# Hand-scheduled Bass kernel for a whole sandwich block: attention, top-2 expert FFN and four layer norms, pipelined over sixteen batches

A Trainium2 kernel in raw Bass, reviewed for correctness before it was run.

## The reference

~~~python
import numpy as np
import jax
import jax.numpy as jnp
def _softmax(x, axis=-1):
    return jax.nn.softmax(x, axis=axis)
def _gelu(x):
    return jax.nn.gelu(x, approximate=True)
def _silu(x):
    return jax.nn.silu(x)
def _sigmoid(x):
    return jax.nn.sigmoid(x)
def _layernorm(x, axis=-1, eps=1e-05):
    m = jnp.mean(x, axis=axis, keepdims=True)
    v = jnp.var(x, axis=axis, keepdims=True)
    return (x - m) / jnp.sqrt(v + eps)
def _scatter_add(tgt, idx, src, axis=0):
    return tgt.at[idx].add(src)
def _segment_sum(src, seg, n):
    return jax.ops.segment_sum(src, seg, n)
kernel_name = 'mk_sandwich_d1_jaxref_r8_6673c6'
def setup_inputs(seed: int=0):
    np.random.seed(seed)
    _w = jnp.asarray
    def _L0_attn_setup():
        import jax, jax.numpy as jnp
        import numpy as np
        N_FILTERS = 128
        N_HEADS = 16
        key = jax.random.key(seed)
        k1, k2, k3 = jax.random.split(key, 3)
        x = jax.random.normal(k1, (8, 128, N_FILTERS), dtype=jnp.float32)
        w_qkv = jax.random.normal(k2, (N_FILTERS, N_FILTERS * 3), dtype=jnp.float32) * (0.02 / N_FILTERS) ** 0.5
        w_out = jax.random.normal(k3, (N_FILTERS, N_FILTERS), dtype=jnp.float32) * (0.02 / N_FILTERS) ** 0.5
        return {'x': x, 'w_qkv': w_qkv, 'w_out': w_out}
    _L0_attn_in = _L0_attn_setup()
    def _L0_ffn_setup():
        import jax, jax.numpy as jnp
        import numpy as np
        B, S, D = (2, 128, 128)
        E, K, F, FS = (8, 2, 64, 128)
        key = jax.random.key(seed)
        ks = jax.random.split(key, 9)
        s = lambda k, shape, fan: jax.random.normal(k, shape, jnp.float32) * fan ** (-0.5)
        return {'x': jax.random.normal(ks[0], (B, S, D), jnp.float32), 'Wr': s(ks[1], (D, E), D), 'Wg': s(ks[2], (E, D, F), D), 'Wu': s(ks[3], (E, D, F), D), 'Wd': s(ks[4], (E, F, D), F), 'Sg': s(ks[5], (D, FS), D), 'Su': s(ks[6], (D, FS), D), 'Sd': s(ks[7], (FS, D), FS), 'expert_bias': jnp.zeros((E,), jnp.float32)}
    _L0_ffn_in = _L0_ffn_setup()
    _d = {'L0_attn_x': _L0_attn_in['x'], 'L0_attn_w_qkv': _L0_attn_in['w_qkv'], 'L0_attn_w_out': _L0_attn_in['w_out'], 'L0_ffn_Wr': _L0_ffn_in['Wr'], 'L0_ffn_Wg': _L0_ffn_in['Wg'], 'L0_ffn_Wu': _L0_ffn_in['Wu'], 'L0_ffn_Wd': _L0_ffn_in['Wd'], 'L0_ffn_Sg': _L0_ffn_in['Sg'], 'L0_ffn_Su': _L0_ffn_in['Su'], 'L0_ffn_Sd': _L0_ffn_in['Sd'], 'L0_ffn_expert_bias': _L0_ffn_in['expert_bias']}
    _x0 = _d['L0_attn_x']
    _d['L0_attn_x'] = jax.random.normal(jax.random.fold_in(jax.random.key(seed), 1), (16, 256, 128), dtype=_x0.dtype)
    del _x0
    return _d
def reference(L0_attn_x, L0_attn_w_qkv, L0_attn_w_out, L0_ffn_Wr, L0_ffn_Wg, L0_ffn_Wu, L0_ffn_Wd, L0_ffn_Sg, L0_ffn_Su, L0_ffn_Sd, L0_ffn_expert_bias):
    def _L0_attn_ref(x, w_qkv, w_out):
        import jax, jax.numpy as jnp
        import numpy as np
        N_FILTERS = 128
        N_HEADS = 16
        b, n, c = x.shape
        h = N_HEADS
        d = c // h
        qkv = jnp.einsum('bnc,ce->bne', x, w_qkv)
        q, k, v = jnp.split(qkv, 3, axis=-1)
        to_heads = lambda t: t.reshape(b, n, h, d).transpose(0, 2, 1, 3)
        q, k, v = (to_heads(q), to_heads(k), to_heads(v))
        scale = jnp.sqrt(jnp.asarray(c, jnp.float32))
        attn = jnp.einsum('bhnd,bhmd->bhnm', q, k) / scale
        attn = jax.nn.softmax(attn, axis=-1)
        out = jnp.einsum('bhnm,bhmd->bhnd', attn, v)
        out = out.transpose(0, 2, 1, 3).reshape(b, n, c)
        return jnp.einsum('bnc,co->bno', out, w_out)
    def _L0_ffn_ref(x, Wr, Wg, Wu, Wd, Sg, Su, Sd, expert_bias):
        import jax, jax.numpy as jnp
        import numpy as np
        B, S, D = (2, 128, 128)
        E, K, F, FS = (8, 2, 64, 128)
        b, s, d = x.shape
        xf = x.reshape(-1, d)
        T = xf.shape[0]
        logits = xf @ Wr + expert_bias
        top_v, top_i = jax.lax.top_k(logits, K)
        probs = jax.nn.softmax(top_v, axis=-1)
        rw = jnp.zeros_like(logits).at[jnp.arange(T)[:, None], top_i].set(probs)
        gate = jnp.einsum('td,edf->tef', xf, Wg)
        up = jnp.einsum('td,edf->tef', xf, Wu)
        h = jax.nn.silu(gate) * up
        eo = jnp.einsum('tef,efd->ted', h, Wd)
        out = jnp.einsum('te,ted->td', rw, eo)
        out = out + jax.nn.silu(xf @ Sg) * (xf @ Su) @ Sd
        return out.reshape(b, s, d)
    x = L0_attn_x
    x = x + _layernorm(_L0_attn_ref(_layernorm(x, axis=-1), L0_attn_w_qkv, L0_attn_w_out), axis=-1)
    x = x + _layernorm(_L0_ffn_ref(_layernorm(x, axis=-1), L0_ffn_Wr, L0_ffn_Wg, L0_ffn_Wu, L0_ffn_Wd, L0_ffn_Sg, L0_ffn_Su, L0_ffn_Sd, L0_ffn_expert_bias), axis=-1)
    return x
_drawn_inputs = setup_inputs
def setup_inputs(seed=0):
    import zlib
    import numpy as np
    out = dict(_drawn_inputs(seed))
    spreads = {'L0_ffn_expert_bias': (0.0, 0.1)}
    factors = {}
    for name, (base, spread) in spreads.items():
        noise = np.random.default_rng([zlib.crc32(name.encode()), seed]).standard_normal(out[name].shape)
        drawn = base * np.exp(spread * noise) if base else spread * noise
        out[name] = jnp.asarray(drawn.astype(out[name].dtype))
    for name, factor in factors.items():
        out[name] = (out[name] * factor).astype(out[name].dtype)
    return out
~~~

## The kernel

A first version; none has passed the check yet.

The kernel runs the whole layer in one launch, with five engine programs written slot by slot from the `WHEN` table and batches overlapped up to five steps deep. Scores are computed in bf16 from three-way splits of q and k stacked along the contraction. The row maximum is folded into the second score matmul as three extra rows. Softmax denominators come from ones columns in the V operand, and every hand-over between engines uses an explicit counting semaphore.

~~~python
from contextlib import ExitStack
import concourse.bass as bass
from concourse import mybir
F32 = mybir.dt.float32
BF16 = mybir.dt.bfloat16
U32 = mybir.dt.uint32
ALU = mybir.AluOpType
ACT = mybir.ActivationFunctionType
AX = mybir.AxisListType
P = 128
EPS = 1e-5
SLOTS = 16
RING = 3
DMA = 16
PARTS_Q = [(0, 3), (0, 2), (0, 1)]
PARTS_K = [(0, 3), (1, 2), (2, 1)]
ROWS = 48
ROWS_MAX = 51
CHUNKS = 5
ORDER = [4, 0, 1, 2, 3]
LAST_LAG = 5
WHEN = {
    "load_x": (0, 0), "stats1": (0, 2), "rstd1": (0, 2), "apply1": (0, 3), "xT": (0, 4),
    "xT_copy": (0, 4), "qk": (0, 5), "part1": (0, 5), "rest1": (0, 6), "part2": (0, 7),
    "part3": (0, 7), "spill": (0, 8), "stack": (0, 10), "v": (0, 13), "v_copy": (0, 14),
    "maxT": (2, 0), "max1": (2, 0), "max_rest": (2, 1), "max2": (2, 1), "max3": (2, 2),
    "max_spill": (2, 3), "max_stack": (2, 5),
    "pv_copy0": (3, 5), "pv_copy1": (3, 13), "pv_spill0": (3, 6), "pv_spill1": (3, 14),
    "pv_load": (4, 0), "recip": (4, 2), "norm": (4, 3), "proj": (4, 4), "load_x2": (4, 1),
    "stats2": (4, 5), "rstd2": (4, 5), "apply2": (4, 6), "add2": (4, 6),
    "stats3": (4, 7), "rstd3": (4, 7), "apply3": (4, 8), "x3T": (4, 9), "x3T_copy": (4, 9),
    "router": (4, 10), "top": (4, 10), "gate_exp": (4, 11), "gates": (4, 12), "weights": (4, 12),
    "wT": (4, 14), "wT_copy": (4, 15), "w_spill": (4, 15), "w_load": (5, 1),
    "gu0": (4, 10), "gu1": (4, 11), "gu2": (4, 12), "gu3": (4, 13), "gu4": (4, 14),
    "tanh0": (4, 10), "tanh1": (4, 11), "tanh2": (4, 12), "tanh3": (4, 13), "tanh4": (4, 14),
    "h0": (4, 11), "h1": (4, 12), "h2": (4, 13), "h3": (4, 14), "h4": (4, 15),
    "hw0": (5, 2), "hw1": (5, 2), "hw2": (5, 3), "hw3": (5, 3), "down": (5, 5),
    "stats4": (5, 6), "rstd4": (5, 6), "apply4": (5, 7), "add4": (5, 7), "store": (5, 8),
}
S2_SLOT = 8
PV_WHEN = [[(3, 1), (3, 2), (3, 3), (3, 4)], [(3, 9), (3, 10), (3, 11), (3, 12)]]
def head_of(k):
    return 8 * (k % 2) + k // 2
def sandwich(nc, x, w_qkv, w_out, Wr, Wg, Wu, Wd, Sg, Su, Sd, bias, out):
    NB, N, D = x.shape
    E, _, F = Wg.shape
    H = 16
    DH = D // H
    TT = N // P
    SCALE = float(D) ** -0.5
    STEPS = NB + LAST_LAG
    LOOP_FROM = LAST_LAG + 1
    LOOP_TO = LOOP_FROM + RING * ((NB - LOOP_FROM) // RING)
    assert D == P and N == 256 and 2 * F == P and E == 8 and H * DH == D and NB >= LOOP_TO
    with ExitStack() as ctx:
        def sb(name, shape, dt=F32):
            return ctx.enter_context(nc.sbuf_tensor(name, shape, dt))
        def psum(name, shape):
            return ctx.enter_context(nc.psum_tensor(name, shape, F32))
        def sem(name):
            return ctx.enter_context(nc.semaphore(name))
        wqkv_sb = sb("wqkv_sb", [P, 3 * D])
        wqk_sb = sb("wqk_sb", [P, 2, P])
        wout_sb = sb("wout_sb", [P, D])
        wr_sb = sb("wr_sb", [P, E])
        wg_sb = sb("wg_sb", [P, CHUNKS, P])
        wu_sb = sb("wu_sb", [P, CHUNKS, P])
        wd_sb = sb("wd_sb", [P, CHUNKS, D])
        bias_sb = sb("bias_sb", [P, TT, E])
        ident = sb("ident", [P, P])
        iota_i = sb("iota_i", [P, E], mybir.dt.int32)
        iota = sb("iota", [P, E])
        mhalf = sb("mhalf", [P, TT])
        x_sb = sb("x_sb", [P, TT, D])
        xn = sb("xn", [P, TT, D])
        xT = sb("xT", [P, N])
        parts = sb("parts", [P, 6, N], BF16)
        rest = sb("rest", [P, 2 * N])
        qs = [sb(f"qs{r}", [P, 8, N], BF16) for r in range(RING)]
        ks = [sb(f"ks{r}", [P, 8, N], BF16) for r in range(RING)]
        va = [sb(f"va{r}", [P, TT, H, 32]) for r in range(RING)]
        mx = sb("mx", [P, TT, H])
        mparts = sb("mparts", [H, 3, N], BF16)
        mrest = sb("mrest", [H, N])
        pr = sb("pr", [P, H, 2 * N])
        pv_sb = sb("pv_sb", [P, 2, N])
        oc = sb("oc", [P, N])
        den = sb("den", [P, N])
        rden = sb("rden", [P, N])
        on = sb("on", [P, N])
        st = {L: sb(f"st{L}", [P, TT, 6]) for L in (1, 2, 3, 4)}
        mv = {L: sb(f"mv{L}", [P, TT, 2]) for L in (1, 2, 3, 4)}
        vareps = {L: sb(f"vareps{L}", [P, TT]) for L in (1, 2, 3, 4)}
        rs = {L: sb(f"rs{L}", [P, TT]) for L in (1, 2, 3, 4)}
        x_res = sb("x_res", [P, TT, D])
        y2 = sb("y2", [P, TT, D])
        x2 = [sb(f"x2_{r}", [P, TT, D]) for r in range(RING)]
        x3 = sb("x3", [P, TT, D])
        x3T = sb("x3T", [P, N])
        y4 = sb("y4", [P, TT, D])
        x4 = sb("x4", [P, TT, D])
        lg = sb("lg", [P, TT, E])
        top_v = sb("top_v", [P, TT, 8])
        top_i = sb("top_i", [P, TT, 8], U32)
        top_f = sb("top_f", [P, TT, 2])
        gd = sb("gd", [P, TT])
        ge = sb("ge", [P, TT])
        g1 = sb("g1", [P, TT])
        gp = sb("gp", [P, 2, TT])
        wa = sb("wa", [P, 2, TT, E])
        rw = sb("rw", [P, TT, E])
        rwT = sb("rwT", [E, N])
        rwb = sb("rwb", [P, 4, N])
        th = sb("th", [P, 2, N])
        ha = sb("ha", [P, 2, N])
        hb = sb("hb", [P, CHUNKS, N])
        hw = sb("hw", [P, 4, N])
        s1p = [psum(f"s1p{n}", [P, TT, N]) for n in range(2)]
        s2p = [psum(f"s2p{n}", [P, TT, N]) for n in range(2)]
        pvp = psum("pvp", [P, 512])
        bank_a = psum("bank_a", [P, 512])
        bank_d = [psum(f"bank_d{n}", [P, 512]) for n in range(2)]
        qk_dram = [nc.dram_tensor(f"qk_dram{r}", [6, 2, DH, 8, N], BF16).ap() for r in range(RING)]
        max_dram = nc.dram_tensor("max_dram", [3, H, N], BF16).ap()
        pv_dram = nc.dram_tensor("pv_dram", [2, P, N], F32).ap()
        rw_dram = nc.dram_tensor("rw_dram", [E, N], F32).ap()
        names = """w_load x_load x_res_load qk_spilled qk_stacked max_spilled max_stacked pv_spilled pv_loaded
            rw_spilled rw_loaded stored consts iota_i_done zeroed ones_done wqk_done
            ln_x3T xT_done xT_copied qk_done part1_done rest1_done part2_done part3_done v_done v_copied
            s1_done max_done maxT_done max1_done max_rest_done max2_done max3_done
            s2_done exp_done pv_done pv_copied recip_done norm_done proj_done add2_done
            x3T_done x3T_copied router_done logits_done topv_done topi_done topf_done gd_done
            gexp_done g1_done gp1_done gp2_done wa_done rw_done wT_done wT_copied
            gu_done tanh_done ha_done h_done hw_done down_done add4_done""".split()
        S = {n: sem(n) for n in names}
        for L in (1, 2, 3, 4):
            for what in ("stats", "aggr", "vareps", "rstd", "applied"):
                S[f"{what}{L}"] = sem(f"{what}{L}")
        block = ctx.enter_context(nc.Block())
        def wait(eng, name, per, b, k=0):
            if isinstance(b, int):
                level = per * min(b, NB) + (k if b < NB else 0)
                if b < 0 or level <= 0:
                    return
                eng.wait_ge(S[name], level)
            else:
                eng.wait_ge(S[name], b * per + k if per != 1 else b + k)
        def steps(eng, slots):
            for i in range(LOOP_FROM):
                slots(i, i % RING)
            with eng.Fori(LOOP_FROM, LOOP_TO - RING + 1, RING) as i:
                for r in range(RING):
                    slots(i + r if r else i, (LOOP_FROM + r) % RING)
            for i in range(LOOP_TO, STEPS):
                slots(i, i % RING)
        def live(b):
            return not isinstance(b, int) or 0 <= b < NB
        def due(i, s, name):
            lag, slot = WHEN[name]
            return slot == s and live(i - lag)
        def lag(name):
            return WHEN[name][0]
        @block.sync
        def _(sp):
            sp.dma_start(wqkv_sb[:], w_qkv).then_inc(S["w_load"], DMA)
            def load_weights():
                sp.dma_start(wr_sb[:], Wr).then_inc(S["w_load"], DMA)
                sp.dma_start(wg_sb[:, 4, :], Sg).then_inc(S["w_load"], DMA)
                sp.dma_start(wu_sb[:, 4, :], Su).then_inc(S["w_load"], DMA)
                sp.dma_start(wd_sb[:, 4, :], Sd).then_inc(S["w_load"], DMA)
                for e2 in range(2):
                    es = slice(4 * e2, 4 * e2 + 4)
                    half = slice(F * e2, F * e2 + F)
                    sp.dma_start(wg_sb[:, 0:4, half], Wg[es].rearrange("c d f -> d c f")).then_inc(S["w_load"], DMA)
                    sp.dma_start(wu_sb[:, 0:4, half], Wu[es].rearrange("c d f -> d c f")).then_inc(S["w_load"], DMA)
                    sp.dma_start(wd_sb[half, 0:4, :], Wd[es].rearrange("c f d -> f c d")).then_inc(S["w_load"], DMA)
                for t in range(TT):
                    sp.dma_start(bias_sb[:, t, :], bias.rearrange("(a e) -> a e", a=1).broadcast_to([P, E])).then_inc(S["w_load"], DMA)
                for gj in range(8):
                    for u in range(2):
                        sp.dma_start(wout_sb[16 * gj + 8 * u:16 * gj + 8 * u + 8, :],
                                     w_out[64 * u + 8 * gj:64 * u + 8 * gj + 8, :]).then_inc(S["w_load"], DMA)
            def slots(i, r):
                for s in range(SLOTS):
                    if due(i, s, "load_x"):
                        b = i
                        wait(sp, "applied1", TT, b)
                        sp.dma_start(x_sb[:], x[b].rearrange("(t p) d -> p t d", p=P)).then_inc(S["x_load"], DMA)
                        if isinstance(i, int) and i == 0:
                            load_weights()
                    if due(i, s, "spill"):
                        b = i
                        wait(sp, "part2_done", 1, b, 1)
                        wait(sp, "part3_done", 1, b, 1)
                        wait(sp, "qk_stacked", 12 * DMA, b - 2)
                        sp.dma_start(qk_dram[r].rearrange("a u d x n -> (u d x) a n"), parts[:]).then_inc(S["qk_spilled"], DMA)
                    if due(i, s, "stack"):
                        b = i
                        wait(sp, "qk_spilled", DMA, b, DMA)
                        wait(sp, "s2_done", H, b - 2)
                        wait(sp, "qk_stacked", 12 * DMA, b)
                        for u in range(2):
                            row = 64 * u
                            for n in range(3):
                                first, count = PARTS_Q[n]
                                src = qk_dram[r][2 * first:2 * (first + count):2, u].rearrange("a d x n -> a d (x n)")
                                sp.dma_start(qs[r][row:row + 8 * count], src).then_inc(S["qk_stacked"], DMA)
                                first, count = PARTS_K[n]
                                src = qk_dram[r][2 * first + 1:2 * first + 2, u].rearrange("a d x n -> a d (x n)").broadcast_to([count, DH, 8 * N])
                                sp.dma_start(ks[r][row:row + 8 * count], src).then_inc(S["qk_stacked"], DMA)
                                row += 8 * count
                    if due(i, s, "max_spill"):
                        b = i - lag("max_spill")
                        wait(sp, "max2_done", 1, b, 1)
                        wait(sp, "max3_done", 1, b, 1)
                        wait(sp, "max_stacked", 2 * DMA, b)
                        sp.dma_start(max_dram.rearrange("a h n -> h a n"), mparts[:]).then_inc(S["max_spilled"], DMA)
                    if due(i, s, "max_stack"):
                        b = i - lag("max_stack")
                        wait(sp, "max_spilled", DMA, b, DMA)
                        wait(sp, "s2_done", H, b - 2)
                        q = qs[(r - lag("max_stack")) % RING]
                        for u in range(2):
                            sp.dma_start(q[64 * u + ROWS:64 * u + ROWS_MAX], max_dram[:, 8 * u:8 * u + 8, :]).then_inc(S["max_stacked"], DMA)
                    for g in range(2):
                        if due(i, s, f"pv_spill{g}"):
                            b = i - lag(f"pv_spill{g}")
                            wait(sp, "pv_copied", 2, b, g + 1)
                            wait(sp, "pv_loaded", 2 * DMA, b)
                            sp.dma_start(pv_dram[g], pv_sb[:, g, :]).then_inc(S["pv_spilled"], DMA)
                    if due(i, s, "pv_load"):
                        b = i - lag("pv_load")
                        wait(sp, "pv_spilled", 2 * DMA, b, 2 * DMA)
                        wait(sp, "norm_done", 1, b)
                        rows = pv_dram.rearrange("g (j k) n -> (g j) k n", k=32)
                        sp.dma_start(oc[:], rows[:, 0:16, :]).then_inc(S["pv_loaded"], DMA)
                        sp.dma_start(den[:], rows[:, 16:32, :]).then_inc(S["pv_loaded"], DMA)
                    if due(i, s, "load_x2"):
                        b = i - lag("load_x2")
                        wait(sp, "add2_done", 1, b)
                        sp.dma_start(x_res[:], x[b].rearrange("(t p) d -> p t d", p=P)).then_inc(S["x_res_load"], DMA)
                    if due(i, s, "w_spill"):
                        b = i - lag("w_spill")
                        wait(sp, "wT_copied", 1, b, 1)
                        wait(sp, "rw_loaded", 2 * DMA, b)
                        sp.dma_start(rw_dram, rwT[:]).then_inc(S["rw_spilled"], DMA)
                    if due(i, s, "w_load"):
                        b = i - lag("w_load")
                        wait(sp, "rw_spilled", DMA, b, DMA)
                        wait(sp, "hw_done", 4, b)
                        for e2 in range(2):
                            src = rw_dram[4 * e2:4 * e2 + 4].rearrange("(a c) n -> a (c n)", a=1).broadcast_to([F, 4 * N])
                            sp.dma_start(rwb[F * e2:F * e2 + F].rearrange("p c n -> p (c n)"), src).then_inc(S["rw_loaded"], DMA)
                    if due(i, s, "store"):
                        b = i - lag("store")
                        wait(sp, "add4_done", 1, b, 1)
                        sp.dma_start(out[b].rearrange("(t p) d -> p t d", p=P), x4[:]).then_inc(S["stored"], DMA)
            steps(sp, slots)
            sp.wait_ge(S["stored"], DMA * NB)
        @block.tensor
        def _(pe):
            pe.wait_ge(S["consts"], 3)
            pe.wait_ge(S["wqk_done"], 2)
            def s1(b, r, k):
                h = head_of(k)
                row = 64 * (h // 8)
                if k == 0:
                    wait(pe, "qk_stacked", 12 * DMA, b, 12 * DMA)
                    pe.wait_ge(S["ones_done"], 1) if isinstance(b, int) and b == 0 else None
                wait(pe, "max_done", H, b, k - 1)
                for c in range(TT):
                    mm = pe.matmul(s1p[k % 2][:, c, :], qs[r][row:row + ROWS, h % 8, c * P:(c + 1) * P],
                                   ks[r][row:row + ROWS, h % 8, :], start=True, stop=True)
                mm.then_inc(S["s1_done"], 1)
            def s2(b, r, k):
                h = head_of(k)
                row = 64 * (h // 8)
                if k == 0:
                    wait(pe, "max_stacked", 2 * DMA, b, 2 * DMA)
                wait(pe, "exp_done", H, b, k - 1)
                for c in range(TT):
                    mm = pe.matmul(s2p[k % 2][:, c, :], ks[r][row:row + ROWS_MAX, h % 8, c * P:(c + 1) * P],
                                   qs[r][row:row + ROWS_MAX, h % 8, :], start=True, stop=True)
                mm.then_inc(S["s2_done"], 1)
            def pv(b, r, g, n):
                u, c = n // TT, n % TT
                if n == 0:
                    wait(pe, "exp_done", H, b, 8 * g + 8)
                    wait(pe, "v_copied", 1, b, 1)
                    wait(pe, "pv_copied", 2, b, g)
                for j in range(4):
                    k = 8 * g + 2 * j + u
                    mm = pe.matmul(pvp[32 * j:32 * j + 32, 0:N], va[r][:, c, k, :], pr[:, k, c * N:(c + 1) * N],
                                   start=(n == 0), stop=(n == 3))
                if n == 3:
                    mm.then_inc(S["pv_done"], 1)
            def slots(i, r):
                for s in range(SLOTS):
                    if due(i, s, "maxT"):
                        b = i - lag("maxT")
                        wait(pe, "max_done", H, b, H)
                        wait(pe, "v_copied", 1, b + 1, 1)
                        wait(pe, "wT_copied", 1, b - 3, 1)
                        for c in range(TT):
                            mm = pe.transpose(bank_a[0:H, c * P:(c + 1) * P], mx[:, c, :], ident[:])
                        mm.then_inc(S["maxT_done"], 1)
                    if live(i - 1):
                        s1(i - 1, (r - 1) % RING, s)
                    b = i - 2 if s >= S2_SLOT else i - 3
                    if live(b):
                        s2(b, (r - (2 if s >= S2_SLOT else 3)) % RING, (s - S2_SLOT) % SLOTS)
                    for g in range(2):
                        for n in range(4):
                            l, slot = PV_WHEN[g][n]
                            if slot == s and live(i - l):
                                pv(i - l, (r - l) % RING, g, n)
                    if due(i, s, "xT"):
                        b = i
                        wait(pe, "applied1", TT, b, TT)
                        wait(pe, "max_rest_done", 1, b - 2, 1)
                        for c in range(TT):
                            mm = pe.transpose(bank_a[:, c * P:(c + 1) * P], xn[:, c, :], ident[:])
                        mm.then_inc(S["xT_done"], 1)
                    if due(i, s, "qk"):
                        wait(pe, "xT_copied", 1, i, 1)
                        for n in range(2):
                            mm = pe.matmul(bank_a[:, n * N:(n + 1) * N], wqk_sb[:, n, :], xT[:], start=True, stop=True)
                        mm.then_inc(S["qk_done"], 1)
                    if due(i, s, "v"):
                        wait(pe, "rest1_done", 1, i, 1)
                        for c in range(TT):
                            mm = pe.matmul(bank_a[:, c * P:(c + 1) * P], xT[:, c * P:(c + 1) * P],
                                           wqkv_sb[:, 2 * D:3 * D].rearrange("p (u x d) -> p x u d", u=2, x=8),
                                           start=True, stop=True)
                        mm.then_inc(S["v_done"], 1)
                    if due(i, s, "proj"):
                        b = i - lag("proj")
                        if isinstance(b, int) and b == 0:
                            pe.wait_ge(S["w_load"], DMA * 29)
                        wait(pe, "norm_done", 1, b, 1)
                        wait(pe, "h_done", CHUNKS, b - 1, 4)
                        for c in range(TT):
                            mm = pe.matmul(bank_d[0][:, c * P:(c + 1) * P], on[:, c * P:(c + 1) * P], wout_sb[:],
                                           start=True, stop=True)
                        mm.then_inc(S["proj_done"], 1)
                    if due(i, s, "x3T"):
                        b = i - lag("x3T")
                        wait(pe, "applied3", TT, b, TT)
                        wait(pe, "h_done", CHUNKS, b)
                        for c in range(TT):
                            mm = pe.transpose(bank_d[1][:, c * P:(c + 1) * P], x3[:, c, :], ident[:])
                        mm.then_inc(S["x3T_done"], 1)
                    if due(i, s, "router"):
                        b = i - lag("router")
                        wait(pe, "x3T_copied", 1, b, 1)
                        wait(pe, "applied4", TT, b)
                        for c in range(TT):
                            mm = pe.matmul(bank_d[0][:, c * E:(c + 1) * E], x3T[:, c * P:(c + 1) * P], wr_sb[:],
                                           start=True, stop=True)
                        mm.then_inc(S["router_done"], 1)
                    for n in range(CHUNKS):
                        if due(i, s, f"gu{n}"):
                            b = i - lag(f"gu{n}")
                            c = ORDER[n]
                            if n == 0:
                                wait(pe, "x3T_copied", 1, b, 1)
                            elif n == 1:
                                wait(pe, "logits_done", 1, b, 1)
                            else:
                                wait(pe, "h_done", CHUNKS, b, n - 1)
                            bank = bank_d[(n + 1) % 2]
                            pe.matmul(bank[:, 0:N], wg_sb[:, c, :], x3T[:], start=True, stop=True)
                            pe.matmul(bank[:, N:2 * N], wu_sb[:, c, :], x3T[:], start=True, stop=True).then_inc(S["gu_done"], 1)
                    if due(i, s, "wT"):
                        b = i - lag("wT")
                        wait(pe, "rw_done", 1, b, 1)
                        wait(pe, "v_copied", 1, b + 4, 1)
                        for c in range(TT):
                            mm = pe.transpose(bank_a[0:E, c * P:(c + 1) * P], rw[:, c, :], ident[:])
                        mm.then_inc(S["wT_done"], 1)
                    if due(i, s, "down"):
                        b = i - lag("down")
                        wait(pe, "hw_done", 4, b, 4)
                        wait(pe, "h_done", CHUNKS, b, CHUNKS)
                        wait(pe, "applied2", TT, b + 1, TT)
                        for c in range(TT):
                            for n in range(CHUNKS):
                                src = hw[:, n, c * P:(c + 1) * P] if n < 4 else hb[:, 4, c * P:(c + 1) * P]
                                mm = pe.matmul(bank_d[0][:, c * P:(c + 1) * P], src, wd_sb[:, n, :],
                                               start=(n == 0), stop=(n == CHUNKS - 1))
                        mm.then_inc(S["down_done"], 1)
            steps(pe, slots)
        @block.scalar
        def _(act):
            def slots(i, r):
                for s in range(SLOTS):
                    b = i - 2 if s >= S2_SLOT else i - 3
                    if live(b):
                        k = (s - S2_SLOT) % SLOTS
                        wait(act, "s2_done", H, b, k + 1)
                        wait(act, "pv_done", 2, b - 1, k // 8 + 1)
                        nc.scalar.activation(pr[:, k, :], s2p[k % 2][:].rearrange("p c n -> p (c n)"),
                                             ACT.Exp, scale=SCALE).then_inc(S["exp_done"], 1)
                    if due(i, s, "max1"):
                        b = i - lag("max1")
                        wait(act, "maxT_done", 1, b, 1)
                        wait(act, "max_spilled", DMA, b)
                        nc.scalar.activation(mparts[:, 0, :], bank_a[0:H, 0:N], ACT.Copy, scale=-1.0).then_inc(S["max1_done"], 1)
                    if due(i, s, "max2"):
                        b = i - lag("max2")
                        wait(act, "max_rest_done", 1, b, 1)
                        wait(act, "max_spilled", DMA, b)
                        nc.scalar.copy(mparts[:, 1, :], mrest[:]).then_inc(S["max2_done"], 1)
                    if due(i, s, "xT_copy"):
                        wait(act, "xT_done", 1, i, 1)
                        wait(act, "v_done", 1, i)
                        nc.scalar.copy(xT[:], bank_a[:, 0:N]).then_inc(S["xT_copied"], 1)
                    if due(i, s, "part1"):
                        wait(act, "qk_done", 1, i, 1)
                        wait(act, "qk_spilled", DMA, i)
                        nc.scalar.copy(parts[:, 0:2, :].rearrange("p a n -> p (a n)"), bank_a[:]).then_inc(S["part1_done"], 1)
                    if due(i, s, "part2"):
                        wait(act, "rest1_done", 1, i, 1)
                        nc.scalar.copy(parts[:, 2:4, :].rearrange("p a n -> p (a n)"), rest[:]).then_inc(S["part2_done"], 1)
                    if due(i, s, "v_copy"):
                        b = i
                        wait(act, "v_done", 1, b, 1)
                        wait(act, "pv_done", 2, b - 2)
                        dst = va[r][:].rearrange("p c (x u) k -> p (c x) (u k)", u=2)
                        for u in range(2):
                            cp = nc.scalar.copy(dst[:, :, 40 * u:40 * u + DH],
                                                bank_a[:, 0:N].rearrange("p (x u d) -> p x u d", u=2, d=DH)[:, :, u, :])
                        cp.then_inc(S["v_copied"], 1)
                    for g in range(2):
                        if due(i, s, f"pv_copy{g}"):
                            b = i - lag(f"pv_copy{g}")
                            wait(act, "pv_done", 2, b, g + 1)
                            wait(act, "pv_spilled", 2 * DMA, b - 1, DMA * (g + 1))
                            nc.scalar.copy(pv_sb[:, g, :], pvp[:, 0:N]).then_inc(S["pv_copied"], 1)
                    if due(i, s, "x3T_copy"):
                        b = i - lag("x3T_copy")
                        wait(act, "x3T_done", 1, b, 1)
                        wait(act, "gu_done", CHUNKS, b)
                        nc.scalar.copy(x3T[:], bank_d[1][:, 0:N]).then_inc(S["x3T_copied"], 1)
                    for n in range(CHUNKS):
                        if due(i, s, f"tanh{n}"):
                            b = i - lag(f"tanh{n}")
                            wait(act, "gu_done", CHUNKS, b, n + 1)
                            wait(act, "ha_done", CHUNKS, b, n - 1)
                            nc.scalar.activation(th[:, n % 2, :], bank_d[(n + 1) % 2][:, 0:N], ACT.Tanh, scale=0.5).then_inc(S["tanh_done"], 1)
                    if due(i, s, "gate_exp"):
                        b = i - lag("gate_exp")
                        wait(act, "gd_done", 1, b, 1)
                        wait(act, "gp2_done", 1, b)
                        nc.scalar.activation(ge[:], gd[:], ACT.Exp).then_inc(S["gexp_done"], 1)
                    if due(i, s, "wT_copy"):
                        b = i - lag("wT_copy")
                        wait(act, "wT_done", 1, b, 1)
                        wait(act, "rw_spilled", DMA, b)
                        nc.scalar.copy(rwT[:], bank_a[0:E, 0:N]).then_inc(S["wT_copied"], 1)
            steps(act, slots)
        @block.vector
        def _(dve):
            for r in range(RING):
                nc.vector.memset(ks[r][:], 1.0)
            nc.vector.memset(mhalf[:], -0.5).then_inc(S["consts"], 1)
            for r in range(RING):
                nc.vector.memset(va[r][:], 0.0).then_inc(S["zeroed"], 1)
            dve.wait_ge(S["zeroed"], RING)
            for r in range(RING):
                dst = va[r][:].rearrange("p c (x u) k -> p (c x) (u k)", u=2)
                for u in range(2):
                    one = nc.vector.memset(dst[:, :, 40 * u + 16:40 * u + 24], 1.0)
            one.then_inc(S["ones_done"], 1)
            dve.wait_ge(S["w_load"], DMA)
            for n in range(2):
                nc.vector.tensor_copy(wqk_sb[:, n, :].rearrange("p (u d x) -> p u d x", u=2, d=DH),
                                      wqkv_sb[:, n * D:(n + 1) * D].rearrange("p (u x d) -> p u d x", u=2, x=8)).then_inc(S["wqk_done"], 1)
            dve.wait_ge(S["iota_i_done"], 1)
            nc.vector.tensor_copy(iota[:], iota_i[:]).then_inc(S["consts"], 1)
            def stats(L, b, tiles):
                wait(dve, f"aggr{L}", TT, b)
                for t in range(TT):
                    nc.vector.bn_stats(st[L][:, t, :], tiles(t)).then_inc(S[f"stats{L}"], 1)
                wait(dve, f"stats{L}", TT, b, TT)
                wait(dve, f"applied{L}", TT, b)
                for t in range(TT):
                    nc.vector.bn_aggr(mv[L][:, t, :], st[L][:, t, :]).then_inc(S[f"aggr{L}"], 1)
            def apply(L, b, dst, tiles):
                wait(dve, f"rstd{L}", 1, b, 1)
                for t in range(TT):
                    nc.vector.tensor_scalar(dst[:, t, :], tiles(t), mv[L][:, t, 0:1], rs[L][:, t:t + 1],
                                            ALU.subtract, ALU.mult).then_inc(S[f"applied{L}"], 1)
            def half(bank):
                return lambda t: bank[:, t * P:(t + 1) * P]
            def slots(i, r):
                for s in range(SLOTS):
                    if due(i, s, "max_rest"):
                        b = i - lag("max_rest")
                        wait(dve, "max1_done", 1, b, 1)
                        wait(dve, "max3_done", 1, b)
                        nc.vector.scalar_tensor_tensor(out=mrest[:], in0=bank_a[0:H, 0:N], scalar=-1.0, in1=mparts[:, 0, :],
                                                       op0=ALU.mult, op1=ALU.subtract).then_inc(S["max_rest_done"], 1)
                    if live(i - 1):
                        b = i - 1
                        wait(dve, "s1_done", H, b, s + 1)
                        if s == 0:
                            wait(dve, "maxT_done", 1, b)
                        nc.vector.tensor_reduce(mx[:, :, head_of(s)], s1p[s % 2][:], AX.X, ALU.max).then_inc(S["max_done"], 1)
                    if due(i, s, "stats1"):
                        wait(dve, "x_load", DMA, i, DMA)
                        stats(1, i, lambda t: x_sb[:, t, :])
                    if due(i, s, "apply1"):
                        wait(dve, "xT_done", 1, i)
                        apply(1, i, xn, lambda t: x_sb[:, t, :])
                    if due(i, s, "rest1"):
                        b = i
                        wait(dve, "part1_done", 1, b, 1)
                        wait(dve, "part3_done", 1, b)
                        nc.vector.tensor_tensor(rest[:], bank_a[:], parts[:, 0:2, :].rearrange("p a n -> p (a n)"),
                                                ALU.subtract).then_inc(S["rest1_done"], 1)
                    if due(i, s, "recip"):
                        b = i - lag("recip")
                        wait(dve, "pv_loaded", 2 * DMA, b, 2 * DMA)
                        wait(dve, "norm_done", 1, b)
                        nc.vector.reciprocal(rden[:], den[:]).then_inc(S["recip_done"], 1)
                    if due(i, s, "stats2"):
                        b = i - lag("stats2")
                        wait(dve, "proj_done", 1, b, 1)
                        stats(2, b, half(bank_d[0]))
                    if due(i, s, "apply2"):
                        b = i - lag("apply2")
                        wait(dve, "add2_done", 1, b)
                        apply(2, b, y2, half(bank_d[0]))
                    if due(i, s, "stats3"):
                        b = i - lag("stats3")
                        x2b = x2[(r - lag("stats3")) % RING]
                        wait(dve, "add2_done", 1, b, 1)
                        stats(3, b, lambda t: x2b[:, t, :])
                    if due(i, s, "apply3"):
                        b = i - lag("apply3")
                        x2b = x2[(r - lag("apply3")) % RING]
                        wait(dve, "x3T_done", 1, b)
                        apply(3, b, x3, lambda t: x2b[:, t, :])
                    if due(i, s, "top"):
                        b = i - lag("top")
                        wait(dve, "router_done", 1, b, 1)
                        wait(dve, "topi_done", TT, b)
                        nc.vector.tensor_tensor(lg[:].rearrange("p t e -> p (t e)"), bank_d[0][:, 0:TT * E],
                                                bias_sb[:].rearrange("p t e -> p (t e)"), ALU.add).then_inc(S["logits_done"], 1)
                        wait(dve, "logits_done", 1, b, 1)
                        wait(dve, "gd_done", 1, b)
                        for t in range(TT):
                            nc.vector.max(top_v[:, t, :], lg[:, t, :]).then_inc(S["topv_done"], 1)
                        wait(dve, "topv_done", TT, b, TT)
                        wait(dve, "gexp_done", 1, b)
                        nc.vector.tensor_tensor(gd[:], top_v[:, :, 1], top_v[:, :, 0], ALU.subtract).then_inc(S["gd_done"], 1)
                        wait(dve, "topf_done", 1, b)
                        for t in range(TT):
                            nc.vector.max_index(top_i[:, t, :], top_v[:, t, :], lg[:, t, :]).then_inc(S["topi_done"], 1)
                        wait(dve, "topi_done", TT, b, TT)
                        wait(dve, "wa_done", 2 * TT, b)
                        nc.vector.tensor_copy(top_f[:], top_i[:, :, 0:2]).then_inc(S["topf_done"], 1)
                    if due(i, s, "gates"):
                        b = i - lag("gates")
                        wait(dve, "gexp_done", 1, b, 1)
                        wait(dve, "gp1_done", 1, b)
                        nc.vector.tensor_scalar(g1[:], ge[:], 1.0, None, ALU.add).then_inc(S["g1_done"], 1)
                        wait(dve, "g1_done", 1, b, 1)
                        wait(dve, "wa_done", 2 * TT, b)
                        nc.vector.reciprocal(gp[:, 0, :], g1[:]).then_inc(S["gp1_done"], 1)
                        wait(dve, "gp1_done", 1, b, 1)
                        nc.vector.tensor_tensor(gp[:, 1, :], gp[:, 0, :], ge[:], ALU.mult).then_inc(S["gp2_done"], 1)
                    for n in range(CHUNKS):
                        if due(i, s, f"h{n}"):
                            b = i - lag(f"h{n}")
                            bank = bank_d[(n + 1) % 2]
                            wait(dve, "tanh_done", CHUNKS, b, n + 1)
                            wait(dve, "h_done", CHUNKS, b, n - 1)
                            nc.vector.scalar_tensor_tensor(out=ha[:, n % 2, :], in0=th[:, n % 2, :], scalar=1.0, in1=bank[:, 0:N],
                                                           op0=ALU.add, op1=ALU.mult).then_inc(S["ha_done"], 1)
                            wait(dve, "ha_done", CHUNKS, b, n + 1)
                            wait(dve, "down_done", 1, b)
                            nc.vector.scalar_tensor_tensor(out=hb[:, ORDER[n], :], in0=ha[:, n % 2, :], scalar=0.5, in1=bank[:, N:2 * N],
                                                           op0=ALU.mult, op1=ALU.mult).then_inc(S["h_done"], 1)
                    if due(i, s, "stats4"):
                        b = i - lag("stats4")
                        wait(dve, "down_done", 1, b, 1)
                        stats(4, b, half(bank_d[0]))
                    if due(i, s, "apply4"):
                        b = i - lag("apply4")
                        wait(dve, "add4_done", 1, b)
                        apply(4, b, y4, half(bank_d[0]))
            steps(dve, slots)
        @block.gpsimd
        def _(pool):
            nc.gpsimd.memset(ident[:], 0.0).then_inc(S["iota_i_done"], 1)
            pool.wait_ge(S["iota_i_done"], 1)
            nc.gpsimd.affine_select(out=ident[:], in_=ident[:], compare_op=ALU.not_equal, fill=1.0, base=0,
                                    pattern=[[-1, P]], channel_multiplier=1).then_inc(S["consts"], 1)
            nc.gpsimd.iota(iota_i[:], pattern=[[1, E]], base=0, channel_multiplier=0).then_inc(S["iota_i_done"], 1)
            pool.wait_ge(S["consts"], 3)
            def rstd(L, b):
                wait(pool, f"aggr{L}", TT, b, TT)
                wait(pool, f"rstd{L}", 1, b)
                nc.gpsimd.tensor_scalar(vareps[L][:], mv[L][:, :, 1], EPS, None, ALU.add).then_inc(S[f"vareps{L}"], 1)
                wait(pool, f"vareps{L}", 1, b, 1)
                wait(pool, f"applied{L}", TT, b)
                nc.gpsimd.tensor_tensor(rs[L][:], vareps[L][:], mhalf[:], ALU.pow).then_inc(S[f"rstd{L}"], 1)
            def flat(tile):
                return tile[:].rearrange("p t d -> p (t d)")
            def slots(i, r):
                for s in range(SLOTS):
                    for L in (1, 2, 3, 4):
                        if due(i, s, f"rstd{L}"):
                            rstd(L, i - lag(f"rstd{L}"))
                    if due(i, s, "max3"):
                        b = i - lag("max3")
                        wait(pool, "max2_done", 1, b, 1)
                        wait(pool, "max_spilled", DMA, b)
                        nc.gpsimd.tensor_tensor(mparts[:, 2, :], mrest[:], mparts[:, 1, :], ALU.subtract).then_inc(S["max3_done"], 1)
                    if due(i, s, "part3"):
                        b = i
                        wait(pool, "part2_done", 1, b, 1)
                        wait(pool, "qk_spilled", DMA, b)
                        nc.gpsimd.tensor_tensor(parts[:, 4:6, :].rearrange("p a n -> p (a n)"), rest[:],
                                                parts[:, 2:4, :].rearrange("p a n -> p (a n)"), ALU.subtract).then_inc(S["part3_done"], 1)
                    if due(i, s, "norm"):
                        b = i - lag("norm")
                        wait(pool, "recip_done", 1, b, 1)
                        wait(pool, "proj_done", 1, b)
                        nc.gpsimd.tensor_tensor(on[:], oc[:], rden[:], ALU.mult).then_inc(S["norm_done"], 1)
                    if due(i, s, "add2"):
                        b = i - lag("add2")
                        wait(pool, "applied2", TT, b, TT)
                        wait(pool, "x_res_load", DMA, b, DMA)
                        wait(pool, "add4_done", 1, b - 2)
                        nc.gpsimd.tensor_tensor(flat(x2[(r - lag("add2")) % RING]), flat(y2), flat(x_res), ALU.add).then_inc(S["add2_done"], 1)
                    if due(i, s, "weights"):
                        b = i - lag("weights")
                        wait(pool, "gp2_done", 1, b, 1)
                        wait(pool, "topf_done", 1, b, 1)
                        wait(pool, "rw_done", 1, b)
                        for a in range(2):
                            for t in range(TT):
                                nc.gpsimd.tensor_scalar(wa[:, a, t, :], iota[:], top_f[:, t, a:a + 1], gp[:, a, t:t + 1],
                                                        ALU.is_equal, ALU.mult).then_inc(S["wa_done"], 1)
                        wait(pool, "wa_done", 2 * TT, b, 2 * TT)
                        wait(pool, "wT_done", 1, b)
                        nc.gpsimd.tensor_tensor(flat(rw), wa[:, 0].rearrange("p t e -> p (t e)"),
                                                wa[:, 1].rearrange("p t e -> p (t e)"), ALU.add).then_inc(S["rw_done"], 1)
                    for n in range(4):
                        if due(i, s, f"hw{n}"):
                            b = i - lag(f"hw{n}")
                            if n == 0:
                                wait(pool, "rw_loaded", 2 * DMA, b, 2 * DMA)
                                wait(pool, "down_done", 1, b)
                            wait(pool, "h_done", CHUNKS, b, n + 2)
                            nc.gpsimd.tensor_tensor(hw[:, n, :], hb[:, n, :], rwb[:, n, :], ALU.mult).then_inc(S["hw_done"], 1)
                    if due(i, s, "add4"):
                        b = i - lag("add4")
                        wait(pool, "applied4", TT, b, TT)
                        wait(pool, "stored", DMA, b)
                        nc.gpsimd.tensor_tensor(flat(x4), flat(y4), flat(x2[(r - lag("add4")) % RING]), ALU.add).then_inc(S["add4_done"], 1)
            steps(pool, slots)
_INS = ["L0_attn_x", "L0_attn_w_qkv", "L0_attn_w_out", "L0_ffn_Wr", "L0_ffn_Wg", "L0_ffn_Wu", "L0_ffn_Wd",
        "L0_ffn_Sg", "L0_ffn_Su", "L0_ffn_Sd", "L0_ffn_expert_bias"]
def kernel(**inputs):
    import numpy as _np
    import concourse.bacc as _bacc
    from concourse import mybir as _mybir
    from concourse.bass_utils import run_bass_kernel_spmd as _run
    nc = _bacc.Bacc("TRN2", target_bir_lowering=False, num_devices=1)
    arrays, args = {}, []
    for name in _INS:
        a = _np.ascontiguousarray(inputs[name])
        arrays[f"in_{name}_dram"] = a
        args.append(nc.dram_tensor(f"in_{name}_dram", a.shape, _mybir.dt.from_np(a.dtype), kind="ExternalInput").ap())
    shape = inputs["L0_attn_x"].shape
    args.append(nc.dram_tensor("out_0_dram", shape, _mybir.dt.float32, kind="ExternalOutput").ap())
    sandwich(nc, *args)
    r = _run(nc, [arrays], core_ids=[0])
    return r.results[0]["out_0_dram"]
~~~

## The check

The check is the build for the chip, then a run in the instruction-level simulator with its race detector on. The run must end, and the outputs must be finite and agree with the reference within bounds. The ways it can end:

A. it passes
B. a data race: two accesses to the same memory (SBUF, PSUM or DRAM) that nothing orders, a PSUM bank conflict among them
C. a semaphore race: a wait that different increments can meet, or an increment or clear that is not ordered with a wait and can change what the wait sees
D. deadlock or hang: instructions wait on each other for ever, whether the build finds the cycle, the simulator stops, or the run times out
E. NaN or inf turns up in an output or on the way
F. wrong values: finite, but they differ from the reference by more than the check allows
G. a read of memory that was never written or still holds another tile's data, or an access out of bounds
H. the build refuses the kernel: no space, an operand or instruction that the hardware rules do not allow, or a check of the builder such as low-precision accumulation
I. the chip stops the program with an error

## The review, before the run

**Space and layouts.** SBUF use is roughly 120 KiB per partition, and the PSUM tensors take exactly eight banks. There are about 85 semaphores. The loop covers i = 6..14, and the ring index agrees with the prologue and the epilogue.

The (u d x) ordering of q and k is consistent. The six split products fill 48 rows, and the negated max meets ones in rows 48..50. Value and denominator rows match the permuted `wout_sb`. Expert chunk c holds experts c and 4+c in `wg_sb`, `wd_sb` and `rwb` alike. Even and odd `k` use different row tiles and different score banks.

**Numerics.** The three-part split keeps scores near fp32. The tanh form of silu and the two-way gate softmax are right.

**Weight semaphore (least trusted).** The first DMA, into `wqkv_sb`, increments `w_load`. SP then issues x and the 28 DMAs of `load_weights()` on that same semaphore, without waiting. DVE runs `dve.wait_ge(S["w_load"], DMA)`, which is 16 out of an eventual 464.

The Trainium skill (DMA: Bandwidth & Descriptors) says DMAs on one queue do not complete in order, and that two in flight on one semaphore can fill each other's count. Level 16 can therefore be reached by other loads while `wqkv_sb` is still landing. The later wait for `DMA * 29` is the full sum and is safe.

`pv_spilled` has a milder copy. `pv_copy0` waits for an odd multiple of 16 while both spills of the earlier batch may be in flight. The other DMA semaphores are kept to one group in flight, for example by `wait(sp, "qk_stacked", 12 * DMA, b)` before a stack.

**Iota.** Pool increments `iota_i_done` first for the `ident` memset and again for the iota. DVE waits only for 1 before `tensor_copy(iota[:], iota_i[:])`. Nothing orders the iota write before that read; the level should be 2.

**bank_a.** In steady state `maxT` at step i waits for `v_copied` of batch i-1, and this protects the next `xT`. At i = 1 `maxT` is not live, and the `max_rest_done` wait in `xT` is skipped because b-2 is negative. PE can then write `xT(1)` into `bank_a` with nothing ordering it after ACT's `v_copy(0)`. This is a real unordered pair, though a late one in time. The drain end is covered, because `s2` waits for `max_stacked`.

**bank_d and progress.** `down` for batch i-5 is at PE slot 5 and runs `wait(pe, "applied2", TT, b + 1, TT)`. That needs `apply2` of batch i-4, which DVE reaches in slot 6. DVE's slot 6 begins with the reduction that waits for `s1_done` of k = 6. PE issues that matmul only in its own slot 6, after `down`.

At i = 5 this means `down(0)` waits for `applied2` ≥ 4, while DVE waits for `s1_done` ≥ 16·4+7 = 71. PE has issued only 70, so the two block each other for ever. The run cannot end even with the earlier faults repaired.

**Closed.**
- `th[0]` and `ha[0]` across batches: the count is one short, but `x3T` waits for all h of the previous batch.
- `x2` ring: guarded by `add4_done` at b-2.
- `qs`/`ks` ring: guarded by `s2_done` at H·(b-2).
- `mv`, `rs`, `pr`, `hb`, `hw`, `rwb`: each has a reuse wait.
- `bias_sb`: covered through `router_done`, behind the full weight count.

**Build.** Stack and load DMAs pair [24, 8, 256] with [3, 8, 2048], and [128, 256] with [8, 16, 256]. Element counts agree, so a refusal is possible but not expected.

**Which comes first.** The ambiguous `w_load` wait is met in DVE's preamble, ahead of the iota read. The `bank_a` pair arises at step 1 and the deadlock at step 5. A detector that reports at once stops at the weight wait, unless it takes DMAs of one queue as ordered; then a data race is next. A detector that reports only at the end would leave the deadlock as the first failure.

A 1%, B 27%, C 35%, D 26%, E 1%, F 1%, G 2%, H 6%, I 1%

Forecast: C

## The result

The version failed with a semaphore race.

~~~text
SemaphoreRace: DVE (I-4093) waits for semaphore $100 w_load >= 16, which can be met by SP (I-52) (incremented it to 16) and also by SP (I-76) (incremented it to 384): on hardware the wait may pass after either.
~~~

## The repair

A later version passed the same check. Against the failing version:

~~~diff
--- before.py
+++ after.py
@@ -23,19 +23,19 @@
     "load_x": (0, 0), "stats1": (0, 2), "rstd1": (0, 2), "apply1": (0, 3), "xT": (0, 4),
     "xT_copy": (0, 4), "qk": (0, 5), "part1": (0, 5), "rest1": (0, 6), "part2": (0, 7),
     "part3": (0, 7), "spill": (0, 8), "stack": (0, 10), "v": (0, 13), "v_copy": (0, 14),
-    "maxT": (2, 0), "max1": (2, 0), "max_rest": (2, 1), "max2": (2, 1), "max3": (2, 2),
-    "max_spill": (2, 3), "max_stack": (2, 5),
+    "maxT": (2, 1), "max1": (2, 1), "max_rest": (2, 2), "max2": (2, 2), "max3": (2, 3),
+    "max_spill": (2, 4), "max_stack": (2, 6),
     "pv_copy0": (3, 5), "pv_copy1": (3, 13), "pv_spill0": (3, 6), "pv_spill1": (3, 14),
     "pv_load": (4, 0), "recip": (4, 2), "norm": (4, 3), "proj": (4, 4), "load_x2": (4, 1),
     "stats2": (4, 5), "rstd2": (4, 5), "apply2": (4, 6), "add2": (4, 6),
     "stats3": (4, 7), "rstd3": (4, 7), "apply3": (4, 8), "x3T": (4, 9), "x3T_copy": (4, 9),
-    "router": (4, 10), "top": (4, 10), "gate_exp": (4, 11), "gates": (4, 12), "weights": (4, 12),
-    "wT": (4, 14), "wT_copy": (4, 15), "w_spill": (4, 15), "w_load": (5, 1),
-    "gu0": (4, 10), "gu1": (4, 11), "gu2": (4, 12), "gu3": (4, 13), "gu4": (4, 14),
-    "tanh0": (4, 10), "tanh1": (4, 11), "tanh2": (4, 12), "tanh3": (4, 13), "tanh4": (4, 14),
-    "h0": (4, 11), "h1": (4, 12), "h2": (4, 13), "h3": (4, 14), "h4": (4, 15),
-    "hw0": (5, 2), "hw1": (5, 2), "hw2": (5, 3), "hw3": (5, 3), "down": (5, 5),
-    "stats4": (5, 6), "rstd4": (5, 6), "apply4": (5, 7), "add4": (5, 7), "store": (5, 8),
+    "router": (4, 11), "top": (4, 11), "gate_exp": (4, 12), "gates": (4, 13), "weights": (4, 13),
+    "wT": (4, 15), "wT_copy": (5, 0), "w_spill": (5, 0), "w_load": (5, 2),
+    "gu0": (4, 10), "gu1": (4, 12), "gu2": (4, 13), "gu3": (4, 14), "gu4": (4, 15),
+    "tanh0": (4, 10), "tanh1": (4, 12), "tanh2": (4, 13), "tanh3": (4, 14), "tanh4": (4, 15),
+    "h0": (4, 11), "h1": (4, 13), "h2": (4, 14), "h3": (4, 15), "h4": (5, 0),
+    "hw0": (5, 3), "hw1": (5, 3), "hw2": (5, 4), "hw3": (5, 4), "down": (5, 7),
+    "stats4": (5, 8), "rstd4": (5, 8), "apply4": (5, 9), "add4": (5, 9), "store": (5, 10),
 }
 S2_SLOT = 8
 PV_WHEN = [[(3, 1), (3, 2), (3, 3), (3, 4)], [(3, 9), (3, 10), (3, 11), (3, 12)]]
@@ -124,8 +124,8 @@
         max_dram = nc.dram_tensor("max_dram", [3, H, N], BF16).ap()
         pv_dram = nc.dram_tensor("pv_dram", [2, P, N], F32).ap()
         rw_dram = nc.dram_tensor("rw_dram", [E, N], F32).ap()
-        names = """w_load x_load x_res_load qk_spilled qk_stacked max_spilled max_stacked pv_spilled pv_loaded
-            rw_spilled rw_loaded stored consts iota_i_done zeroed ones_done wqk_done
+        names = """wqkv_load w_load x_load x_res_load qk_spilled qk_stacked max_spilled max_stacked pv_spilled pv_loaded
+            rw_spilled rw_loaded stored consts ident_zeroed iota_i_done zeroed ones_done wqk_done
             ln_x3T xT_done xT_copied qk_done part1_done rest1_done part2_done part3_done v_done v_copied
             s1_done max_done maxT_done max1_done max_rest_done max2_done max3_done
             s2_done exp_done pv_done pv_copied recip_done norm_done proj_done add2_done
@@ -162,7 +162,7 @@
             return WHEN[name][0]
         @block.sync
         def _(sp):
-            sp.dma_start(wqkv_sb[:], w_qkv).then_inc(S["w_load"], DMA)
+            sp.dma_start(wqkv_sb[:], w_qkv).then_inc(S["wqkv_load"], DMA)
             def load_weights():
                 sp.dma_start(wr_sb[:], Wr).then_inc(S["w_load"], DMA)
                 sp.dma_start(wg_sb[:, 4, :], Sg).then_inc(S["w_load"], DMA)
@@ -318,6 +318,8 @@
                         b = i
                         wait(pe, "applied1", TT, b, TT)
                         wait(pe, "max_rest_done", 1, b - 2, 1)
+                        if not live(b - 2):
+                            wait(pe, "v_copied", 1, b - 1, 1)
                         for c in range(TT):
                             mm = pe.transpose(bank_a[:, c * P:(c + 1) * P], xn[:, c, :], ident[:])
                         mm.then_inc(S["xT_done"], 1)
@@ -336,7 +338,7 @@
                     if due(i, s, "proj"):
                         b = i - lag("proj")
                         if isinstance(b, int) and b == 0:
-                            pe.wait_ge(S["w_load"], DMA * 29)
+                            pe.wait_ge(S["w_load"], DMA * 28)
                         wait(pe, "norm_done", 1, b, 1)
                         wait(pe, "h_done", CHUNKS, b - 1, 4)
                         for c in range(TT):
@@ -472,7 +474,7 @@
                 for u in range(2):
                     one = nc.vector.memset(dst[:, :, 40 * u + 16:40 * u + 24], 1.0)
             one.then_inc(S["ones_done"], 1)
-            dve.wait_ge(S["w_load"], DMA)
+            dve.wait_ge(S["wqkv_load"], DMA)
             for n in range(2):
                 nc.vector.tensor_copy(wqk_sb[:, n, :].rearrange("p (u d x) -> p u d x", u=2, d=DH),
                                       wqkv_sb[:, n * D:(n + 1) * D].rearrange("p (u x d) -> p u d x", u=2, x=8)).then_inc(S["wqk_done"], 1)
@@ -594,8 +596,8 @@
             steps(dve, slots)
         @block.gpsimd
         def _(pool):
-            nc.gpsimd.memset(ident[:], 0.0).then_inc(S["iota_i_done"], 1)
-            pool.wait_ge(S["iota_i_done"], 1)
+            nc.gpsimd.memset(ident[:], 0.0).then_inc(S["ident_zeroed"], 1)
+            pool.wait_ge(S["ident_zeroed"], 1)
             nc.gpsimd.affine_select(out=ident[:], in_=ident[:], compare_op=ALU.not_equal, fill=1.0, base=0,
                                     pattern=[[-1, P]], channel_multiplier=1).then_inc(S["consts"], 1)
             nc.gpsimd.iota(iota_i[:], pattern=[[1, E]], base=0, channel_multiplier=0).then_inc(S["iota_i_done"], 1)
~~~

## Which parts matter

Each of these was run through the same check:

- the repair without its part at lines 26 to 27 (from `"maxT": (2, 0), "max1": (2, 0), "max_rest": (2, 1), "max2": (2, 1), "m`) of the failing version: deadlocked ("DeadlockException: Deadlock detected! / simulate(): machine quiescent with 9 timeline(s) still parked — deadlock: /   core 0 I-1193: parked on DeviceAcquire { device: Engine { engine: PE, component: WAIT_STAGE }, role: OTHER, parts: DeviceParts { mask: 65535, mode: 0 } }")
- the repair without its part at lines 32 to 38 (from `"router": (4, 10), "top": (4, 10), "gate_exp": (4, 11), "gates": (4, 1`) of the failing version: deadlocked ("DeadlockException: Deadlock detected! / simulate(): machine quiescent with 43 timeline(s) still parked — deadlock: /   core 0 I-1263: parked on DeviceAcquire { device: Engine { engine: PE, component: WAIT_STAGE }, role: OTHER, parts: DeviceParts { mask: 65535, mode: 0 } }")
- the repair without its part at lines 321 to 321 (from `for c in range(TT):`) of the failing version: failed with a data race ("PsumBankConflict: PSUM bank conflict (core 0): PE WRITE(bank_a) and the earlier Activation READ(bank_a) both use PSUM bank 5, partitions 0-31, and nothing orders them: the earlier instruction is Activation instruction #5 and engine PE is only synchronized with Activation instructions through #3. Two engines may not access one 2048-byte PSUM bank within the same 32-partition quadrant at the same time, reads included and whether or not their bytes overlap (here partitions 0-127 on Activation and 0-127 on PE): the bank is one single-ported RAM per partition")
- the repair without its part at lines 339 to 339 (from `pe.wait_ge(S["w_load"], DMA * 29)`) of the failing version: deadlocked ("DeadlockException: Deadlock detected! / simulate(): machine quiescent with 13 timeline(s) still parked — deadlock: /   core 0 I-1070: parked on SemWait { wait: SyncWait { sync_type: semaphore, id: 101, ant_name: Some("w_load"), wait_mode: sem_ge_imm, wait_value: Some(464), wait_reg: None }, receive_overhead_ns: 12 }")
- only the part of the repair at lines 26 to 27 (from `"maxT": (2, 0), "max1": (2, 0), "max_rest": (2, 1), "max2": (2, 1), "m`) of the failing version: failed with a semaphore race, as before
- only the part of the repair at lines 32 to 38 (from `"router": (4, 10), "top": (4, 10), "gate_exp": (4, 11), "gates": (4, 1`) of the failing version: failed with a semaphore race, as before

## Why

**The fault.** SP starts its program with `sp.dma_start(wqkv_sb[:], w_qkv).then_inc(S["w_load"], DMA)`. At step 0, slot 0 it issues the x load, whose reuse wait is skipped for batch 0. It then runs `load_weights()`, which issues 28 more DMAs on `w_load`: 4 single loads, 6 expert loads, 2 bias loads and 16 pieces of `w_out`. SP waits for nothing in between, so up to 29 DMAs are in flight on one semaphore and the final level is 464.

DVE asks for a part of that sum: `dve.wait_ge(S["w_load"], DMA)`. Level 16 is meant to say that `wqkv_sb` has landed. Any of the other loads can supply those counts.

The message names two of the increments. I-52 raised the level to 16, which makes it the first DMA on the semaphore. I-76 raised it to 384, and 384 / 16 = 24, so it is the 24th. Counted through the code with the x load in second place, the 24th falls 24 instructions after the first, which fits I-52 and I-76. Why the tool picked that one among the later loads is not shown.

**What removes it.** The first DMA gets its own semaphore, `wqkv_load`, and DVE waits on that. With a single DMA on it, level 16 has one meaning, so this is a cure. The two runs that lacked it, each applying one schedule part only, failed as before. All four runs that kept it got past this message.

The change to `DMA * 28` follows from it. Left at 29, PE waits for 464 while `w_load` ends at 448; that run stopped parked on `wait_value: Some(464)`.

**What the other lines do.** The three parts below do nothing for this message, but the repair without any one of them fails.

- Lines 32 to 38. In the failing schedule, PE reaches `down` in slot 5, before its `s1` of slot 6. DVE reaches `apply2` in slot 6, after the reduction there. At step 5, `down` for batch 0 waits for `applied2` ≥ 4, and DVE waits for `s1_done` ≥ 71 with 70 issued. The run without this part deadlocked. The repair moves `down` to slot 7. Which of the other moves on these lines are needed was not run separately.
- Lines 26 to 27. The same repair moves `wT_copy` to (5, 0). With `maxT` still at (2, 0), PE at step 5 meets `maxT` before that slot's `s2`, and `maxT` waits for `wT_copied` of batch 0. ACT meets its exp before `wT_copy`, and the exp waits for `s2_done` ≥ 41 with 40 issued. That run deadlocked. In the failing version `wT_copy` is at (4, 15), so this part only accompanies the other move.
- Line 321. Without the added `v_copied` wait, the run failed on `bank_a`. At step 1 the `max_rest_done` wait is skipped because b - 2 is negative. The message's Activation #5 against #3 fits step 0's ACT copies counted from one: `xT_copy`, `part1`, `part2`, then the two of `v_copy`.

The two schedule deadlock messages name only a parked PE wait stage, so the cycles above come from the code.

**Not settled.** The split of `iota_i_done` into `ident_zeroed` was never removed on its own; the two runs that lacked it also lacked the `w_load` split and stopped there. By the code, the `ident` memset alone could satisfy DVE's wait for 1, leaving the iota write unordered with its read (not run). The failing version with only `w_load` split was not run either.

## On a chip

Yes, it can do harm: the Trainium skill (DMA: Bandwidth & Descriptors) says completion on a queue is not FIFO and that DMAs sharing a semaphore can fill each other's count, with stale data measured on trn2. By the code, DVE could then build `wqk_sb` from a `wqkv_sb` that is still landing, giving wrong values with no error in a version that runs to its end. How often it would strike here is not shown.

## The review in hindsight

The review forecast C and named the cause. The deciding step was to compare the level with the number of DMAs in flight: "Level 16 can therefore be reached by other loads while `wqkv_sb` is still landing." It also placed that wait ahead of its other findings. The `bank_a` conflict was borne out by the run of the repair without line 321. The run without lines 32 to 38 deadlocked, as the `down` finding predicts, though its message does not name the cycle.

One step is wrong: "`pv_copy0` waits for an odd multiple of 16 while both spills of the earlier batch may be in flight." They cannot be. In the same step, PE's `proj` in slot 4 waits for `norm_done` of the earlier batch. That follows `recip`, `pv_loaded` and SP's full wait on `pv_spilled`. PE's `s2` of slot 5 comes after `proj`, and ACT's exp in slot 5, ahead of `pv_copy0`, waits for that `s2`. The repair left `pv_spilled` unchanged and passed.

## What to carry to other kernels

For each DMA semaphore, count the DMAs that may be in flight when a wait runs. A wait for less than the full sum of all DMAs that may have been issued on it by then does not say which data has landed if one that it does not count may be in flight together with one that it counts; a load that is needed early, while others are in flight, wants its own semaphore. When a load is moved to another semaphore, recount the full-sum waits on the old one, since a level that is now too high hangs. After moving slots in a hand-made schedule, recheck each cross-engine wait in code order, and look for reuse waits that are skipped in the first trips.
